# A change to a kernel

A Trainium2 kernel in raw Bass. Each change is traced through the code before it is run; then its result is given, and at the end why.

## The inputs

From the reference program:

~~~python
kernel_name = 'mk_adaln_d2_jaxref_r8_f4f94f'
~~~

The reference program's inputs, by name, type and shape:

~~~text
L0_attn_hidden_states: float32 [8, 512, 128]
L0_attn_Wq: float32 [128, 1024]
L0_attn_Wk: float32 [128, 256]
L0_attn_Wv: float32 [128, 256]
L0_attn_Wo: float32 [1024, 128]
L0_ffn_gate_w: float32 [8, 128]
L0_ffn_w1: float32 [8, 128, 512]
L0_ffn_w2: float32 [8, 512, 128]
L0_c: float32 [8, 128]
L0_wmod: float32 [128, 768]
L1_attn_w_q: float32 [128, 128]
L1_attn_w_k: float32 [128, 128]
L1_attn_w_v: float32 [128, 128]
L1_attn_w_o: float32 [128, 128]
L1_attn_rel_emb: float32 [65, 8]
L1_ffn_W1: float32 [8, 128, 512]
L1_ffn_b1: float32 [8, 512]
L1_ffn_W2: float32 [8, 512, 128]
L1_ffn_b2: float32 [8, 128]
L1_ffn_Wr: float32 [128, 8]
L1_ffn_br: float32 [8]
L1_c: float32 [8, 128]
L1_wmod: float32 [128, 768]
~~~

## The kernel

This version passes the check below. Parts that the changes do not touch are left out, as marked.

~~~python
from contextlib import ExitStack
import concourse.bass as bass
import numpy as np
from concourse import mybir
F32 = mybir.dt.float32
BF16 = mybir.dt.bfloat16
U32 = mybir.dt.uint32
ALU = mybir.AluOpType
ACT = mybir.ActivationFunctionType
AX = mybir.AxisListType
P = 128
B, S, D = 8, 512, 128
NT = S // P
BANK = 512
H0, KV0, HD0 = 16, 4, 64
PAIRS = H0 // 2
H1, HD1 = 16, 8
RMAX = 32
# ... lines 19 to 24 stand in the diff
HALF = 4
EPS = 1e-5
NEG = -1e30
BAND_E0 = P + CH
BAND_W = BAND_E0 + P
KP = KV0 // 2
VW = KV0 * HD0
CW = 3 * P
NU = H0 // GRP * NT
MAX, BV, AUX, CTX = 4, 5, 6, 7
# ... lines 35 to 38 left out
PARTS_K, PARTS_Q = (0, 0, 1, 1, 0, 2), (0, 1, 0, 1, 2, 0)
# ... lines 40 to 42 left out
NG = H1 // GRP
# ... lines 44 to 46 left out
QUAD = 32
QG = P // QUAD
QC = CH // QG
TABLES1 = 2 * S + 4 * D + BAND_W + (NCH + 2) * P + 1 + HD1
FOLDS = QG * QUAD + QC + QC * QC
SLOTS = 256
TILES = 2 * B * S // SLOTS + E - 1
TILES_OF = B * S // SLOTS
# ... lines 55 to 63 left out
        self.engine, self.seen = engine, {}
    def wait_ge(self, sem, value):
        if value > self.seen.get(sem.name, 0):
            self.engine.wait_ge(sem, value)
            self.seen[sem.name] = value
# ... lines 69 to 79 left out
        self.of = of
# ... lines 81 to 95 left out
def rope_tables(seq, dim, pick_even):
    inv = 1.0 / np.float32(10000.0) ** (np.arange(0, dim, 2, dtype=np.float32) / np.float32(dim))
    ang = np.arange(seq, dtype=np.float32)[:, None] * inv.astype(np.float32)[None, :]
    cos, sin = np.cos(ang), np.sin(ang)
    if pick_even:
        cos = np.concatenate([cos, cos], -1)[:, 0::2]
        sin = np.concatenate([sin, sin], -1)[:, 0::2]
    sign = np.where(np.arange(dim) % 2 == 0, 1.0, -1.0)[:, None]
    return np.repeat(cos.T, 2, 0).astype(np.float32), (sign * np.repeat(sin.T, 2, 0)).astype(np.float32)
SWAP = [p ^ 1 for p in range(32)]
def shape_constants():
    c0, s0 = rope_tables(S, HD0, True)
    c1, s1 = rope_tables(S, HD1, False)
    p = np.arange(P)
    out = {
# ... lines 111 to 117 stand in the diff
    fold = np.zeros((P, QG, QUAD), np.float32)
    fold[p, p // QUAD, p % HD1] = 1.0
    out["folds"] = np.concatenate([
        fold.reshape(P, -1), p[:, None] // HD1 % QC == np.arange(QC)[None, :],
        np.tile(np.eye(QC).reshape(1, -1), (P, 1))], 1).astype(np.float32)
    out["before"] = (p[:, None] < p[None, :]).astype(np.float32)
    n = np.arange(NT)
    out["table2"] = np.concatenate([
        np.tile(np.arange(E) * B * S + 1, (P, NT)),
        (np.arange(2)[:, None] * B * S + n[None, :] * P).reshape(1, -1) + p[:, None],
        np.tile(np.arange(TILES_OF) * SLOTS, (P, 1)),
        np.tile(np.arange(TILES), (P, 1))], 1).astype(np.float32)
    empty = np.zeros((SLOTS, ROW), np.uint32)
    empty[:, D] = 2 * B * S
    out["empty"] = empty.view(np.float32)
    keep = np.ones((P, NT * E), np.float32)
# ... lines 134 to 136 left out
def band_index():
    i = np.arange(CH)[:, None]
    e = np.arange(BAND_W)[None, :] - BAND_E0
    return np.clip(e - i, -RMAX, 0) + RMAX
def build(nc, t, out):
    ctx = ExitStack()
    with ctx:
        def sb(name, shape, dt=F32):
            return ctx.enter_context(nc.sbuf_tensor(name, shape, dt))
        def semaphore(name):
            return ctx.enter_context(nc.semaphore(name))
        psum = ctx.enter_context(nc.psum_tensor("psum", [P, 8, BANK], F32))
# ... lines 149 to 153 left out
        ident = sb("ident", [P, P])
        ident_bf = sb("ident_bf", [P, P], BF16)
        neg_ident = sb("neg_ident", [P, P], BF16)
        ones_bf = sb("ones_bf", [P, P], BF16)
        ones_col = sb("ones_col", [P, QUAD])
        folds = sb("folds", [P, FOLDS])
        fold = folds[:, 0:QG * QUAD].rearrange("p (t d) -> p t d", t=QG)
        own_query = folds[:, QG * QUAD:QG * QUAD + QC]
        own_copy = folds[:, QG * QUAD + QC:].rearrange("p (a j) -> p a j", a=QC)
        causal = sb("causal", [P, P], BF16)
        modc = sb("modc", [P, 2, B])
        mod_e = sb("mod_e", [P, 2, B])
# ... lines 166 to 172 stand in the diff
        rope_a = sb("rope_a", [P, 2, S])
        rope_b = sb("rope_b", [P, 2, S])
        raw = sb("raw", [P, 2, S])
        ctx_sum = sb("ctx_sum", [P, 2, 2, BANK])
        gmax = sb("gmax", [P, NT])
# ... lines 178 to 189 left out
        def carve(shape, restart=False):
            if restart:
                Arena.at = 0
            n = int(np.prod(shape))
# ... lines 194 to 227 left out
        y_at = back_at + 10 * BANK + NT * GRP
# ... lines 229 to 234 left out
        Arena.at = tables_at
# ... lines 236 to 241 left out
        scratch = [arena[:, select_at:select_at + SELECT], prob[:, 0, 0:SELECT]]
        prob1, qx = [], prob[:, :, :].rearrange("p z (h s) -> p z h s", h=GRP)
# ... lines 244 to 246 left out
        gm = [a.rearrange("p (c w h j) -> p c w h j", c=NCH, w=2, h=GRP)
              for a in (carve([BANK // 2]), rope_b[:, 1, 0:BANK // 2])]
        Arena.at = back_at
        prob1.append(carve([4, BANK]))
        prob1.append(carve([6, BANK]))
        ctx_recip = carve([NT * GRP])
        assert Arena.at == y_at
        part = place(part_at, [2, 3, S // 2]).bitcast(BF16)
        v_head = place(fetched_at, [2, NT * H1, QUAD])
        assert acc_end <= tables_at - QC * S
        q_copies = arena[:, tables_at - QC * S:tables_at].rearrange("p (a s) -> p a s", a=QC)
        qf = rope_a[:, 1, :]
        ctx_grp = ctx_sum[:, 0, 0, :]
# ... lines 260 to 265 stand in the diff
            small[:, 2 * E + k * NT * E:2 * E + (k + 1) * NT * E].rearrange("p (n e) -> p n e", n=NT)
            for k in range(1, 9))
        rw = [rw0, rw1]
        ngt = small[:, 2 * E + 9 * NT * E:2 * E + 9 * NT * E + NT]
        class Left:
            at = 0
        def leave(shape):
            n = int(np.prod(shape))
# ... lines 274 to 290 left out
        earlier = leave([P // 2]).bitcast(BF16)
# ... lines 292 to 295 left out
        high, low = leave([NT]), leave([NT])
# ... lines 297 to 299 left out
        more = lists[:, 0:E * TILES_OF].rearrange("p (e k) -> p e k", e=E)
# ... lines 301 to 310 left out
        Arena.at = H1 * S + S
        y_sum = carve([2, SLOTS // P, D])
        y_out = carve([SENT, SLOTS // P, D])
        both = carve([B, 2, NT, D])
        parts_dram = nc.dram_tensor("qk_parts", (B, 2, P, 3, S), BF16, kind="Internal").ap()
        q_dram = nc.dram_tensor("q_copies", (B, QUAD, H1, S), F32, kind="Internal").ap()
# ... lines 317 to 323 left out
        def y_of(r):
            g, x = divmod(r, E)
# ... lines 326 to 333 left out
        def scores_of(u):
            i, k0 = u["i"], u["k0"]
            banks = 1 + i // 2
            a = psum[:, k0:k0 + 2 * banks, :].rearrange("p (z k) c -> p z (k c)", z=2)[:, :, 0:(i + 1) * 2 * P]
            return a.rearrange("p z (j c) -> p z j c", c=2 * P)
        def prob_of(u):
            a = prob[:, u["n"] % 2, 0:(u["i"] + 1) * BANK]
# ... lines 341 to 498 left out
        for b in range(B):
# ... lines 500 to 520 left out
            if b == HALF + 1:
                places = [(1, behind), (2, between), (5, behind), (5, behind), (6, between), (7, behind), (9, behind),
                          (9, behind), (10, between), (11, behind)]
                for k, f in enumerate(select(0)):
                    at, where = places[k % len(places)]
# ... lines 526 to 542 left out
        def keys_out(b, at=0):
            add("parts_out", what="key", b=b, at=at)
        def queries_out(b, at=0):
            add("parts_out", what="query", b=b, at=at)
        def copy_out(b, a, at=0):
            add("copy_out", b=b, a=a, at=at)
        def stack(what, b, r, at=0):
            add("stack", what=what, b=b, r=r, at=at)
        def qload(a, q, at=0):
# ... lines 552 to 770 left out
        d_ident, d_c, d_wmod, d_x0, d_x, d_w0, d_wo, d_w1, d_first, d_zero, d_router, d_fill, d_table2 = (
            semaphore(n) for n in ("d_ident", "d_c", "d_wmod", "d_x0", "d_x", "d_w0", "d_wo", "d_w1", "d_first", "d_zero",
                                   "d_router", "d_fill", "d_table2"))
        d_ff0 = [semaphore(f"d_ff0_{x}") for x in range(HALF)]
        d_ff0 += [d_ff0[HALF - 1]] * (E - HALF)
        d_rows = [semaphore(f"d_rows{h}") for h in range(2)]
        d_fetched = [[semaphore(f"d_fetched{f}_{x}") for x in range(E)] for f in range(2)]
        d_added = [semaphore(f"d_added{b}") for b in range(B)]
        d_acc = [semaphore(f"d_acc{z}") for z in range(ABUFS)]
        d_parts = {w: semaphore(f"d_parts_{w}") for w in ("key", "query")}
        d_qf = semaphore("d_qf")
        d_qx = [semaphore(f"d_qx{z}") for z in range(2)]
        d_stack = [{w: semaphore(f"d_stack_{w}{z}") for w in ("key", "query")} for z in range(2)]
        d_out = [semaphore(f"d_out{b}") for b in range(B)]
        d_sent = [semaphore(f"d_sent{z}") for z in range(2)]
        d_pack = [semaphore(f"d_pack{z}") for z in range(PACKS)]
        d_got = [semaphore(f"d_got{z}") for z in range(SENT)]
        d_y = [semaphore(f"d_y{z}") for z in range(SENT)]
        d_both = [semaphore(f"d_both{b}") for b in range(B)]
        tables_ready, row_ready, tiles_ready = (semaphore(n) for n in ("tables_ready", "row_ready", "tiles_ready"))
        turn2_full, got_ready, up2_full, hid2_done, down2_full, y2_drained, y2_ready, out_ready = (
            semaphore(n) for n in ("turn2_full", "got_ready", "up2_full", "hid2_done", "down2_full", "y2_drained",
                                   "y2_ready", "out_ready"))
        meet = semaphore("meet")
        mod_exp, silu_ready, mod_full, mod_ready, consts_ready = (
            semaphore(n) for n in ("mod_exp", "silu_ready", "mod_full", "mod_ready", "consts_ready"))
        aux_full, aux_drained, pool_done, dve_chain = (
# ... lines 798 to 803 stand in the diff
        colmax_ready = {"v": colmax_dve, "a": colmax_act}
        scored1, colmax1_dve, colmax1_act, max_full, max_done, shifted1, prob1_ready = (
            semaphore(n) for n in ("scored1", "colmax1_dve", "colmax1_act", "max_full", "max_done", "shifted1",
                                   "prob1_ready"))
        colmax1_ready = {"v": colmax1_dve, "a": colmax1_act}
        bv_full, bv_done, folded, ctx1_drained = (
            semaphore(n) for n in ("bv_full", "bv_done", "folded", "ctx1_drained"))
        r_shift, r_exp, router_done, e_shift, e_exp, rw_ready = (
            semaphore(n) for n in ("r_shift", "r_exp", "router_done", "e_shift", "e_exp", "rw_ready"))
        rows_full, xin_done, up_full, hid_done, down_full, y_done = (
            semaphore(n) for n in ("rows_full", "xin_done", "up_full", "hid_done", "down_full", "y_done"))
        band_ready, slots_chosen = (semaphore(n) for n in ("band_ready", "slots_chosen"))
# ... lines 816 to 823 left out
        with nc.Block() as block:
            @block.sync
            def _(sp):
                w = Waits(sp)
                sp.dma_start(xn[:, 0:NT, :], x_tok[:, 0:NT, :]).then_inc(d_x0, 16)
                sp.dma_start(ident[:, :], t["ident"]).then_inc(d_ident, 16)
# ... lines 830 to 833 left out
                sp.dma_start(causal_f, t["causal"]).then_inc(d_x, 16)
# ... lines 835 to 838 left out
                for h in range(2):
                    sp.dma_start(added_rows[h].rearrange("(b r) d -> b r d", b=HALF),
                                 t["zeros"].unsqueeze(0).to_broadcast([HALF, S, D])).then_inc(d_zero, 16)
                for e in range(E + 1):
                    sp.dma_start(sent_tiles[e * TILES_OF:(e + 1) * TILES_OF],
                                 t["empty"].unsqueeze(0).to_broadcast([TILES_OF, SLOTS, ROW])).then_inc(d_fill, 16)
                for s in order.steps:
# ... lines 846 to 887 left out
                    elif s.kind == "stack":
                        b, what, r = s["b"], s["what"], s["r"]
                        which, pp, stack = ((0, PARTS_K[r], k_st) if what == "key" else (1, PARTS_Q[r], q_st))
# ... lines 891 to 900 left out
                    elif s.kind == "qload":
# ... lines 902 to 908 left out
                        sp.dma_start(qx[QUAD * q:QUAD * (q + 1), a % 2, :, q * P:(q + 1) * P],
                                     q_dram[b, :, GRP * g:GRP * (g + 1), q * P:(q + 1) * P]).then_inc(d_qx[a % 2], 16)
# ... lines 911 to 946 left out
            def _(pe):
                w = Waits(pe)
                def mm(o, lhsT, rhs, start, stop=True):
                    return pe.matmul(o, lhsT, rhs, start=start, stop=stop, skip_group_check=True)
# ... lines 951 to 966 left out
                def down2(t2):
                    w.wait_ge(y2_drained, t2 - 1)
                    for c in range(FC):
                        w.wait_ge(hid2_done, FC * t2 + c + 1)
                        for h in range(SLOTS // P):
                            ins = mm(psum[:, 5 + 2 * (t2 % 2), h * P:(h + 1) * P], hid1[:, t2 % 2, c, h * P:(h + 1) * P],
# ... lines 973 to 981 left out
                def modulation(rows):
                    for n, (L, j) in enumerate(rows):
                        ins = mm(psum[:, CTX, (L * 6 + j) * B:(L * 6 + j + 1) * B], wmod[:, L, j * D:(j + 1) * D],
                                 modc[:, L, :], start=(L + j == 0))
                    ins.then_inc(mod_full, 1)
                for s in order.steps:
# ... lines 988 to 990 left out
                    elif k == "xload":
# ... lines 992 to 995 left out
                        for n in range(NT):
                            ins = pe.transpose(psum[:, b % 4, n * P:(n + 1) * P], xn[:, b * NT + n, :], ident[:, :])
# ... lines 998 to 1004 left out
                    elif k == "tokens":
# ... lines 1006 to 1009 left out
                        for n in range(NT):
                            ins = pe.transpose(psum[:, AUX, n * P:(n + 1) * P],
                                               xT[:, b * S + n * P:b * S + (n + 1) * P], ident[:, :])
                        ins.then_inc(aux_full, 1)
                    elif k == "norm":
# ... lines 1015 to 1017 left out
                        for n in range(NT):
                            ins = pe.transpose(psum[:, AUX, n * P:(n + 1) * P], tok[:, n, :], ident[:, :])
                        ins.then_inc(aux_full, 1)
                    elif k == "project":
# ... lines 1022 to 1028 left out
                        mm(psum[:, AUX, :], weight, hT[:, b % 2 if L else 0, :], True).then_inc(aux_full, 1)
                    elif k == "value0":
                        w.wait_ge(aux_drained, max(s.aux, drained(normed_h[0, "a", s["b"]])))
                        for n in (2 * s["half"], 2 * s["half"] + 1):
                            ins = mm(psum[:, AUX, (n % 2) * 256:(n % 2 + 1) * 256], hT[:, 0, n * P:(n + 1) * P], wv,
                                     start=(n % 2 == 0))
                        ins.then_inc(aux_full, 1)
                    elif k == "scores":
# ... lines 1037 to 1042 left out
                                                 rotated[0, "key", b, m].pool))
                        for j in range(i + 1):
                            for par in range(2):
                                rows = slice(HD0 * par, HD0 * (par + 1))
                                mm(scores_of(u)[:, par, j, :].rearrange("p (a q) -> p a q", a=2),
# ... lines 1048 to 1056 stand in the diff
                        n = u["n"]
                        by, value = cm_at[n]
# ... lines 1059 to 1079 stand in the diff
                        b, m, i, n = (u[x] for x in ("b", "m", "i", "n"))
                        w.wait_ge(prob_ready, n + 1)
                        w.wait_ge(aux_drained, drained(value_of[b, 1]))
                        w.wait_ge(ctx_drained, n)
                        w.wait_ge(max0_done, min(n + 3, UNITS))
                        for j in range(i + 1):
                            for c in range(3):
                                for h in range(GRP):
                                    d0 = HD0 * (2 * m + h // 2) + QUAD * c
                                    ins = mm(psum[QUAD * h:QUAD * (h + 1), CTX, c * P:(c + 1) * P],
                                             v0[b % 2][:, j, d0:d0 + QUAD] if c < 2 else ones_col[:, :],
                                             prob_of(u)[:, h // 2, j, h % 2 * P:(h % 2 + 1) * P], start=(j + c == 0))
                        ins.then_inc(ctx_full, 1)
                    elif k == "scores1":
                        u = s["u"]
                        b, g, i, h0, nh, n = (u[x] for x in ("b", "g", "i", "h0", "nh", "n"))
                        W = nh * P
# ... lines 1097 to 1101 left out
                        mm(slot(n)[:, i * W:(i + 1) * W], ident_bf[:, :],
                           causal[:, :].unsqueeze(1).to_broadcast([P, nh, P]), True)
                        for j in range(i + 1):
                            for a in range(nh):
                                h = GRP * g + h0 + a
                                mm(slot(n)[:, j * W + a * P:j * W + (a + 1) * P],
# ... lines 1108 to 1110 left out
                        for r in range(4):
                            for q, c, before in band_round(r, i):
                                keys = slice(QUAD * q, QUAD * (q + 1))
                                ins = mm(chunk(slot(n)[keys, (i - before) * W:(i - before + 1) * W], c).rearrange(
# ... lines 1115 to 1119 left out
                    elif k == "maxima1":
# ... lines 1121 to 1126 left out
                        for a in range(u["nh"]):
                            ins = mm(psum[:, MAX, a * P:(a + 1) * P], colmax[:, n % 2, a * P:(a + 1) * P],
                                     ident_bf[:, :], start=(a == 0))
                        ins.then_inc(max_full, 1)
                    elif k == "shift1":
                        u = s["u"]
                        i, nh, n = u["i"], u["nh"], u["n"]
                        W = nh * P
                        w.wait_ge(max_done, n + 1)
                        for j in range(0, i + 1, BANK // W):
                            nj = min(BANK // W, i + 1 - j)
                            for a in range(nh):
                                for q in range(QG):
                                    keys = slice(QUAD * q, QUAD * (q + 1))
                                    ins = mm(slot(n)[keys, j * W:(j + nj) * W].rearrange("p (j c) -> p j c", j=nj)[
                                                 :, :, a * P:(a + 1) * P],
                                             rowmax[:, n % 2, a:a + 1].to_broadcast([P, QUAD]),
                                             neg_ident[:, :].unsqueeze(1).to_broadcast([P, nj, P]), False)
                        ins.then_inc(shifted1, 1)
                    elif k == "bv":
                        G, r, half = s["G"], s["r"], s["half"]
# ... lines 1148 to 1150 left out
                        for c in range(NCH // 2 * half, NCH // 2 * (half + 1)):
                            for before in range(2 if c < 2 else 1):
                                ws = slice(0, 2) if r or not before else slice(1, 2)
                                for q in range(QG):
                                    rows = slice(QUAD * q, QUAD * (q + 1))
# ... lines 1156 to 1194 left out
                    elif k == "sel_load":
                        half = s["half"]
                        rows = HALF * E
                        w.wait_ge(router_done, HALF * (half + 1))
# ... lines 1199 to 1204 left out
                    elif k == "sel_transposed":
                        rows = HALF * E
                        area = scratch[s["half"]]
                        w.wait_ge(slots_chosen, s["half"] + 1)
                        w.wait_ge(aux_drained, s.aux)
                        pe.transpose(psum[:, AUX, 0:rows], area[0:rows, S:S + CAP], ident[0:rows, 0:rows])
                        pe.transpose(psum[:, AUX, rows:2 * rows], area[0:rows, S + 2 * CAP:S + 3 * CAP],
                                     ident[0:rows, 0:rows]).then_inc(aux_full, 1)
# ... lines 1213 to 1276 left out
                    elif k == "finish1":
                        w.wait_ge(aux_drained, max(s.aux, drained(back1_of[s["b"]])))
                        mm(psum[:, AUX, :], wo1, ctx1T, True).then_inc(aux_full, 1)
# ... lines 1280 to 1320 left out
            def _(act):
# ... lines 1322 to 1336 left out
                for s in order.steps:
# ... lines 1338 to 1365 left out
                    elif k == "value0":
                        b, half = s["b"], s["half"]
# ... lines 1368 to 1372 left out
                    elif k == "scores" and s["u"]["i"] == 0:
# ... lines 1374 to 1377 left out
                        act.copy(colmax[:, n % 2, :].rearrange("p (z c) -> p z c", z=2),
                                 scores_of(u)[:, :, 0, :]).then_inc(colmax_act, 1)
# ... lines 1380 to 1387 left out
                    elif k == "scores1" and s["u"]["i"] == 0:
# ... lines 1389 to 1391 left out
                        act.copy(colmax[:, n % 2, :], slot(n)[:, 0:BANK]).then_inc(colmax1_act, 1)
                    elif k == "exp1":
                        u = s["u"]
                        G, i, h0, nh, n = (u[x] for x in ("G", "i", "h0", "nh", "n"))
                        W = nh * P
# ... lines 1397 to 1404 left out
                    elif k == "drain1":
                        G = s["G"]
# ... lines 1407 to 1409 left out
                        act.copy(ctx_grp, psum[:, CTX, :]).then_inc(ctx1_drained, 1)
                    elif k == "values":
# ... lines 1412 to 1416 left out
                        act.copy(ctx_sum[:, 0, n % 2, 0:CW], psum[:, CTX, 0:CW]).then_inc(ctx_drained, 1)
# ... lines 1418 to 1450 left out
                    elif k == "gains":
                        w.wait_ge(aux_full, s.aux + 1)
                        act.copy(gain[:, 4 * s["half"]:4 * s["half"] + 4, :],
# ... lines 1454 to 1470 left out
            def _(dve):
# ... lines 1472 to 1477 left out
                def tile(t2):
# ... lines 1479 to 1483 left out
                    dve.tensor_tensor(y_sum[:, t2 % 2, :, :],
                                      psum[:, 5 + 2 * (t2 % 2), 0:SLOTS].rearrange("p (s d) -> p s d", d=D),
                                      pack[:, t2 % PACKS, 2 * F + FC:PACK].unsqueeze(1).to_broadcast(
# ... lines 1487 to 1489 left out
                    for h in range(SLOTS // P):
                        ins = dve.tensor_scalar(y_out[:, z, h, :], y_sum[:, t2 % 2, h, :], got[:, z, h, D + 1:D + 2],
                                                None, ALU.mult)
                    ins.then_inc(y2_ready, 1)
                def tile_list(n, rows, taken, last):
                    no = tile_no[:, 0:n]
                    chain.mark(dve.tensor_tensor(more, rows.unsqueeze(2).to_broadcast([1, E, TILES_OF]),
                                                 full_tiles.unsqueeze(1).to_broadcast([1, E, TILES_OF]), ALU.is_gt))
                    chain.wait()
                    chain.mark(dve.tensor_reduce(tiles_of, more, AX.X, ALU.add))
                    chain.mark(dve.memset(passed[:, 0, :], 1.0))
                    chain.wait()
                    if last:
                        chain.mark(dve.tensor_tensor(tiles_of, tiles_of, used[:, 0:E], ALU.subtract))
                        chain.wait()
                    chain.mark(dve.tensor_tensor_scan(tiles_to, passed[:, 0, :], tiles_of, 0.0, ALU.mult, ALU.add))
                    chain.mark(dve.tensor_copy(weight, tiles_of))
                    chain.wait()
                    if last:
                        chain.mark(dve.tensor_tensor(weight, weight, used[:, 0:E], ALU.add))
                        chain.wait()
                        chain.mark(dve.tensor_tensor(weight, weight, used[:, 1:E + 1], ALU.subtract))
                    chain.mark(dve.tensor_tensor(
                        passed[:, 0:n, :], no.unsqueeze(2).to_broadcast([1, n, E]),
                        tiles_to.unsqueeze(1).to_broadcast([1, n, E]), ALU.is_ge))
                    chain.wait()
                    chain.mark(dve.tensor_reduce(tile_expert[:, 0:n], passed[:, 0:n, :], AX.X, ALU.add))
                    chain.wait()
                    chain.mark(dve.tensor_tensor(passed[:, 0:n, :], passed[:, 0:n, :],
                                                 weight.unsqueeze(1).to_broadcast([1, n, E]), ALU.mult))
                    chain.mark(dve.tensor_copy(expert_no[:, taken:taken + n], tile_expert[:, 0:n]))
                    chain.wait()
                    chain.mark(dve.tensor_reduce(tile_first[:, 0:n], passed[:, 0:n, :], AX.X, ALU.add))
                    chain.mark(dve.scalar_tensor_tensor(tile_unit[:, 0:n], tile_expert[:, 0:n], float(TILES_OF), no,
                                                        ALU.mult, ALU.add))
                    chain.wait()
                    if last:
                        chain.mark(dve.tensor_scalar(tile_unit[:, 0:n], tile_unit[:, 0:n], used[:, 0:1], None, ALU.add))
                        chain.wait()
                    dve.tensor_tensor(unit_no[:, taken:taken + n], tile_unit[:, 0:n], tile_first[:, 0:n],
                                      ALU.subtract).then_inc(tiles_ready, 1)
                dve.memset(ones_bf[:, :], 1.0)
                dve.memset(ones_col[:, :], 1.0)
                for s in order.steps:
                    k = s.kind
                    if k == "barrier":
                        meet_all(dve, s)
                    elif k == "silu":
                        w.wait_ge(mod_exp, 1)
                        chain.mark(dve.tensor_scalar(mod_e[:, :, :], mod_e[:, :, :], 1.0, None, ALU.add))
                        chain.wait()
                        chain.mark(dve.reciprocal(mod_e[:, :, :], mod_e[:, :, :]))
                        chain.wait()
                        dve.tensor_tensor(modc[:, :, :], modc[:, :, :], mod_e[:, :, :], ALU.mult).then_inc(silu_ready, 1)
# ... lines 1544 to 1549 stand in the diff
                        dve.tensor_copy(mod[:, 0, SH_A, :], psum[:, CTX, 0:n])
                        dve.tensor_scalar(mod[:, 0, SC_A, :], psum[:, CTX, n:n + B], 1.0, None, ALU.add).then_inc(
                            mod_ready, 1)
                    elif k == "mod_signs":
                        n = GA_A * B
                        w.wait_ge(mod_full, 2)
                        chain.mark(dve.tensor_copy(mod[:, :, :, :].rearrange("p a b c -> p (a b c)")[:, n:],
                                                   psum[:, CTX, n:12 * B]))
# ... lines 1558 to 1560 left out
                        for n, j in enumerate((GA_A, GA_B)):
                            g, sgn, mag = mod[:, :, j, :], modg[:, :, n, 0, :], modg[:, :, n, 1, :]
                            chain.mark(dve.tensor_scalar(sgn, g, 0.0, 2.0, ALU.is_ge, ALU.mult))
                            chain.wait()
                            dve.tensor_scalar(sgn, sgn, -1.0, None, ALU.add)
                            chain.mark(dve.tensor_scalar(mag, g, -1.0, None, ALU.mult))
                            chain.wait()
                            chain.mark(dve.tensor_tensor(mag, mag, g, ALU.max))
                            chain.wait()
                            chain.mark(dve.tensor_scalar(mag, mag, 0.25, None, ALU.max))
                            chain.wait()
# ... lines 1572 to 1578 stand in the diff
                        if L == 0 and which == "a":
                            w.wait_ge(d_x if b else d_x0, XREST if b else 16)
                        else:
                            w.wait_ge(aux_drained, drained(tokened[L, which, b]))
                        for n in range(NT):
# ... lines 1584 to 1589 left out
                    elif k == "center":
# ... lines 1591 to 1595 left out
                        for n in range(NT):
                            ins = dve.tensor_scalar(tok[:, n, :], tok[:, n, :], moments[:, n, 0:1], rstd[:, n:n + 1],
                                                    ALU.subtract, ALU.mult)
                        ins.then_inc(normed, 1)
                    elif k == "project" and not s["L"] and s["b"] == 0:
# ... lines 1601 to 1605 left out
                        dve.tensor_tensor(rope_a[:, z, :], raw[:, z, :], rope0[:, 0, :], ALU.mult).then_inc(rot_a, 1)
# ... lines 1607 to 1617 left out
                    elif k == "scores":
                        u = s["u"]
                        i, n = u["i"], u["n"]
                        if i:
                            w.wait_ge(max0_full, n - 1)
                            w.wait_ge(scored, n + 1)
                            dve.tensor_reduce(colmax[:, n % 2, :].rearrange("p (z c) -> p z c", z=2),
                                              scores_of(u).rearrange("p z j c -> p z c j"),
                                              AX.X, ALU.max).then_inc(colmax_dve, 1)
                    elif k == "maxima":
                        n = s["u"]["n"]
# ... lines 1629 to 1635 stand in the diff
                        dve.reciprocal(ctx_sum[:, 0, n % 2, 2 * P:CW], ctx_sum[:, 0, n % 2, 2 * P:CW]).then_inc(recip, 1)
                    elif k == "out_proj":
                        b, i = s["b"], s["i"]
                        cols = slice(b * S + i * P, b * S + (i + 1) * P)
                        w.wait_ge(aux_full, s.aux + 1)
                        dve.scalar_tensor_tensor(xT[:, cols], psum[:, AUX, 0:P], mod[:, 0, GA_A, b:b + 1], xT[:, cols],
                                                 ALU.mult, ALU.add).then_inc(aux_drained, 1)
                    elif k == "router0":
                        b = s["b"]
                        w.wait_ge(aux_drained, drained(s))
                        chain.mark(dve.tensor_reduce(gmax[:, :], gexp[:, :, :], AX.X, ALU.max))
                        chain.wait()
                        dve.tensor_tensor(gexp[:, :, :], gexp[:, :, :], gmax[:, :].unsqueeze(2).to_broadcast([P, NT, E]),
                                          ALU.subtract).then_inc(r_shift, 1)
                        w.wait_ge(r_exp, b + 1)
                        chain.mark(dve.tensor_reduce(gsum[:, :], gexp[:, :, :], AX.X, ALU.add))
# ... lines 1652 to 1654 left out
                        dve.tensor_tensor(prob_tok[:, :, b, :], gexp[:, :, :],
                                          gsum[:, :].unsqueeze(2).to_broadcast([P, NT, E]),
                                          ALU.mult).then_inc(router_done, 1)
                    elif k.startswith("sel_"):
                        half = s["half"]
                        rows = HALF * E
                        area = scratch[half][0:rows]
                        work, gates, token_f = area[:, 0:S], area[:, S:S + CAP], area[:, S + 2 * CAP:S + 3 * CAP]
                        token = area[:, S + CAP:S + 2 * CAP].bitcast(U32)
                        if k == "sel_load":
                            if half:
                                w.wait_ge(ctx_full, UNITS)
                            w.wait_ge(aux_full, s.aux + 1)
                            dve.tensor_copy(work, psum[0:rows, AUX, :]).then_inc(aux_drained, 1)
                            w.wait_ge(aux_drained, drained(s))
                        elif k == "sel_eight":
                            eight = slice(8 * s["r"], 8 * s["r"] + 8)
# ... lines 1672 to 1677 left out
                        else:
# ... lines 1679 to 1683 left out
                            dve.tensor_copy(slot_token[:, half * rows:(half + 1) * rows], psum[:, AUX, rows:2 * rows])
                            dve.tensor_copy(slot_gate[:, half * HALF:(half + 1) * HALF, :].rearrange("p b e -> p (b e)"),
                                            psum[:, AUX, 0:rows]).then_inc(aux_drained, 1)
                    elif k == "x1":
                        b = s["b"]
                        cols = slice(b * S, (b + 1) * S)
                        w.wait_ge(aux_full, s.aux + 1)
                        dve.scalar_tensor_tensor(xT[:, cols], psum[:, AUX, :], mod[:, 0, GA_B, b:b + 1], xT[:, cols],
                                                 ALU.mult, ALU.add).then_inc(aux_drained, 1)
                    elif k == "down0":
                        r = s["r"]
                        g, x = divmod(r, E)
# ... lines 1696 to 1700 left out
                        dve.tensor_tensor(y_of(r).rearrange("p (b d) -> p b d", b=TWO),
                                          psum[:, 4 + r % 2, 0:TWO * D].rearrange("p (b d) -> p b d", b=TWO),
                                          slot_gate[:, g * TWO:(g + 1) * TWO, x].unsqueeze(2).to_broadcast(
                                              [P, TWO, D]), ALU.mult).then_inc(y_done, 1)
                    elif k == "first_place":
# ... lines 1706 to 1708 left out
                        dve.tensor_scalar(band, band, rel0_col[:, 0:1], None, ALU.subtract).then_inc(band_ready, 1)
# ... lines 1710 to 1726 left out
                    elif k == "scores1" and s["u"]["i"]:
                        u = s["u"]
                        i, n = u["i"], u["n"]
                        W = u["nh"] * P
                        w.wait_ge(max_full, n - 1)
                        w.wait_ge(scored1, n + 1)
                        dve.tensor_reduce(colmax[:, n % 2, 0:W],
                                          slot(n)[:, 0:(i + 1) * W].rearrange("p (j c) -> p c j", c=W),
                                          AX.X, ALU.max).then_inc(colmax1_dve, 1)
                    elif k == "maxima1":
# ... lines 1737 to 1740 left out
                        dve.tensor_reduce(rowmax[:, n % 2, 0:nh],
                                          psum[:, MAX, 0:nh * P].rearrange("p (h k) -> p h k", k=P),
                                          AX.X, ALU.max).then_inc(max_done, 1)
                    elif k == "own":
# ... lines 1745 to 1747 left out
                        dve.tensor_tensor(gm[s["r"]].rearrange("p c w h j -> p (c w h) j"),
                                          band_values.rearrange("p c w h j -> p (c w h) j"),
                                          own_query.unsqueeze(1).to_broadcast([P, BANK // 2 // QC, QC]),
                                          ALU.mult).then_inc(bv_done, 1)
                    elif k == "turn":
# ... lines 1753 to 1757 left out
                        dve.tensor_tensor(ctx_tok[:, :, GRP * g:GRP * (g + 1), :],
                                          psum[:, AUX, :].rearrange("p (n h c) -> p n h c", n=NT, h=GRP)[:, :, :, 0:HD1],
                                          ctx_recip.rearrange("p (n h) -> p n h", n=NT).unsqueeze(3).to_broadcast(
                                              [P, NT, GRP, HD1]), ALU.mult).then_inc(aux_drained, 1)
                    elif k == "finish1":
# ... lines 1763 to 1765 left out
                        dve.scalar_tensor_tensor(xT[:, cols], psum[:, AUX, :], mod[:, 1, GA_A, b:b + 1], xT[:, cols],
                                                 ALU.mult, ALU.add).then_inc(aux_drained, 1)
                    elif k == "router1":
                        w.wait_ge(d_router, 48)
                        w.wait_ge(aux_full, s.aux + 1)
                        dve.tensor_tensor(sc, psum[:, AUX, 0:NT * E].rearrange("p (n e) -> p n e", n=NT),
                                          br_row.unsqueeze(1).to_broadcast([P, NT, E]), ALU.add).then_inc(aux_drained, 1)
# ... lines 1773 to 1787 left out
                    elif k == "chosen1":
# ... lines 1789 to 1794 left out
                        dve.tensor_tensor(ex, sc, top[:, :, 0:1].to_broadcast([P, NT, E]), ALU.subtract).then_inc(
                            e_shift, 1)
                    elif k == "weights1":
# ... lines 1798 to 1809 left out
                        dve.tensor_tensor(rw[b % 2], ex, ngt.unsqueeze(2).to_broadcast([P, NT, E]), ALU.mult).then_inc(
# ... lines 1811 to 2020 left out
def kernel(**inputs):
# ... lines 2022 to 2024 left out
    rows = np.arange(H0 * HD0).reshape(KP, 2, 2, 2, 2, QUAD)
# ... lines 2026 to 2051 left out
~~~

## The check

Each version is built for the chip and then run in the instruction-level simulator with its race detector on. The run must end, and the outputs must be finite and agree with the reference within bounds. A version can fail by a data race, a semaphore race, a deadlock, NaN or inf, wrong values, a read of memory that it has not written, or a refusal by the build. The simulator fills memory that was never written with NaN and refuses most reads of bytes that still belong to an earlier tile. The race detector takes semaphore waits and drains, with what follows from them, as order. Queue order serves between TensorE's matmuls and transposes, except in the row-tile case below; on another engine it does not order a compute instruction's write after an earlier compute instruction's read, whatever the distance. It also counts as data races, when nothing orders them, two engines on one PSUM bank and 32-partition quadrant, reads included; two matmuls from different row tiles of one tiling mode into one bank and quadrant; and two Pool instructions in which different Q7 cores both read or both write the same 16 partitions, the cores being counted from each operand's start partition. A wait on an engine's compute instruction covers its earlier compute instructions. Most reads of SBUF or PSUM bytes last written under another tensor's name are refused, padding included.

## Change 1, to the kernel above

~~~diff
--- before.py
+++ after.py
@@ -19,6 +19,7 @@
 CH = 16
 NCH = P // CH
 GRP = 4
+HQ = P // 2
 E, F = 8, 512
 FC = F // P
 CAP = 2 * S // E
@@ -111,7 +112,8 @@
         "rope0": np.stack([np.tile(c0, (P // HD0, 1)), np.tile(s0, (P // HD0, 1))], 1),
         "rope1": np.stack([np.tile(c1, (P // HD1, 1)), np.tile(s1, (P // HD1, 1))], 1),
         "ident": np.eye(P, dtype=np.float32),
-        "causal": np.where(p[:, None] <= p[None, :], 0.0, NEG).astype(np.float32),
+        "causal": np.stack([np.where(p[:, None] <= p[None, :], 0.0, NEG)] + [
+            np.where(p[:, None] % HQ + HQ * half >= p[None, :], 0.0, -NEG) for half in range(2)], 1).astype(np.float32),
         "first_token": (np.arange(HALF * E)[:, None] // E * S).astype(np.float32),
         "zeros": np.zeros((S, D), np.float32),
     }
@@ -166,7 +168,7 @@
         mod = sb("mod", [P, 2, 6, B])
         modg = sb("modg", [P, 2, 2, 2, B])
         prob = sb("prob", [P, 2, 4 * BANK])
-        causal_f = prob[:, 0, 0:P]
+        causal_f = prob[:, 0, 0:3 * P].rearrange("p (a c) -> p a c", a=3)
         colmax = sb("colmax", [P, 2, BANK], BF16)
         rowmax = sb("rowmax", [P, 2, GRP], BF16)
         hT = sb("hT", [P, 2, S])
@@ -260,6 +262,9 @@
         ctx_tok = ctx_sum[:, 1, 0, :].rearrange("p (n h d) -> p n h d", n=NT, h=H1)
         rest = ctx_sum[:, 0, 1, :]
         xn1 = ctx_sum[:, 1, 1, :].rearrange("p (n d) -> p n d", n=NT)
+        spread = ctx_sum[:, 1, 0, :].bitcast(BF16)[:, 0:2 * GRP * HQ].rearrange("p (z h q) -> p z h q", z=2, h=GRP)
+        neg_half = ctx_sum[:, 1, 1, 0:HQ // 2].bitcast(BF16)
+        later_keys = ctx_sum[:, 1, 1, HQ // 2:HQ // 2 + P].bitcast(BF16).rearrange("p (a c) -> p a c", a=2)
         small = raw[:, 1, :]
         wr, br_row, keep = small[:, 0:E], small[:, E:2 * E], small[:, 2 * E:2 * E + NT * E]
         sc, gt, eq1, cum1, ex, rw0, rw1, top = (
@@ -798,6 +803,7 @@
             semaphore(n) for n in ("aux_full", "aux_drained", "pool_done", "dve_chain"))
         x_full, x_loaded, moments_ready, normed, rot_a, swapped, key_rest = (
             semaphore(n) for n in ("x_full", "x_loaded", "moments_ready", "normed", "rot_a", "swapped", "key_rest"))
+        rowmax_made = semaphore("rowmax_made")
         scored, colmax_dve, colmax_act, max0_full, max0_done, shifted, prob_ready, ctx_full, ctx_drained, recip = (
             semaphore(n) for n in ("scored", "colmax_dve", "colmax_act", "max0_full", "max0_done", "shifted",
                                    "prob_ready", "ctx_full", "ctx_drained", "recip"))
@@ -1048,9 +1054,13 @@
                                    kT[z][rows, m, j * P:(j + 1) * P], qT[z][rows, 2 * q:2 * q + 2, i * P:(i + 1) * P],
                                    start=(j % 2 == 0))
                         w.wait_ge(consts_ready, 1)
-                        for par in range(2):
-                            ins = mm(scores_of(u)[:, par, i, :], ident_bf[:, :],
-                                     causal[:, :].unsqueeze(1).to_broadcast([P, 2, P]), False)
+                        for half in range(2):
+                            for par in range(2):
+                                rows = slice(HQ * par, HQ * (par + 1))
+                                ins = mm(scores_of(u)[:, par, i, :].rearrange("p (a q) -> p a q", a=2)[
+                                             :, :, HQ * half:HQ * (half + 1)],
+                                         later_keys[rows, half, :],
+                                         neg_half[rows, :].unsqueeze(1).to_broadcast([HQ, 2, HQ]), False)
                         ins.then_inc(scored, 1)
                     elif k == "maxima":
                         u = s["u"]
@@ -1059,21 +1069,25 @@
                         w.wait_ge(colmax_ready[by], value)
                         w.wait_ge(ctx_drained, n - 2)
                         w.wait_ge(max0_done, n)
-                        for h in range(GRP):
-                            ins = mm(psum[:, CTX, h * P:(h + 1) * P], colmax[:, n % 2, h * P:(h + 1) * P],
-                                     ident_bf[:, :], start=(h == 0))
+                        for x in range(GRP):
+                            a, half = divmod(x, 2)
+                            for quad in range(GRP):
+                                par, low = divmod(quad, 2)
+                                at = (2 * par + a) * P + half * HQ + low * QUAD
+                                ins = mm(psum[QUAD * quad:QUAD * (quad + 1), CTX, x * P:(x + 1) * P],
+                                         colmax[:, n % 2, at:at + QUAD], ident_bf[:, :], start=(x == 0))
                         ins.then_inc(max0_full, 1)
                     elif k == "shift":
                         u = s["u"]
                         i, n = u["i"], u["n"]
                         w.wait_ge(max0_done, n + 1)
-                        for h in range(GRP):
-                            par, a = divmod(h, 2)
-                            for j in range(0, i + 1, 2):
-                                nj = min(2, i + 1 - j)
-                                ins = mm(scores_of(u)[:, par, j:j + nj, a * P:(a + 1) * P],
-                                         rowmax[:, n % 2, h:h + 1].to_broadcast([P, P]),
-                                         neg_ident[:, :].unsqueeze(1).to_broadcast([P, nj, P]), False)
+                        for j in range(0, i + 1, 2):
+                            nj = min(2, i + 1 - j)
+                            for par in range(2):
+                                rows = slice(HQ * par, HQ * (par + 1))
+                                ins = mm(scores_of(u)[:, par, j:j + nj, :].rearrange("p j (x q) -> p j x q", q=HQ),
+                                         ones_bf[rows, :],
+                                         spread[rows, n % 2, :, :].unsqueeze(1).to_broadcast([HQ, nj, GRP, HQ]), False)
                         ins.then_inc(shifted, 1)
                     elif k == "values":
                         u = s["u"]
@@ -1544,6 +1558,7 @@
                         w.wait_ge(d_ident, 16)
                         dve.tensor_copy(ident_bf[:, :], ident[:, :])
                         dve.tensor_scalar(neg_ident[:, :], ident[:, :], -1.0, None, ALU.mult)
+                        dve.scalar_tensor_tensor(neg_half, ident[:, 0:HQ], -1.0, ident[:, HQ:P], ALU.mult, ALU.subtract)
                     elif k == "mod_first":
                         n = SC_A * B
                         w.wait_ge(mod_full, 1)
@@ -1572,7 +1587,8 @@
                             ins = dve.tensor_tensor(g, sgn, mag, ALU.mult)
                         ins.then_inc(mod_ready, 1)
                         w.wait_ge(d_x, XREST)
-                        dve.tensor_copy(causal[:, :], causal_f).then_inc(consts_ready, 1)
+                        dve.tensor_copy(causal[:, :], causal_f[:, 0, :])
+                        dve.tensor_copy(later_keys, causal_f[:, 1:3, :]).then_inc(consts_ready, 1)
                     elif k == "stat":
                         L, which, b = s["L"], s["which"], s["b"]
                         tok, _, _, _ = tokens_of(L, which, b)
@@ -1629,7 +1645,11 @@
                         w.wait_ge(max0_full, n + 1)
                         w.wait_ge(shifted, n - 1)
                         dve.tensor_reduce(rowmax[:, n % 2, :], psum[:, CTX, :].rearrange("p (h k) -> p h k", h=GRP),
-                                          AX.X, ALU.max).then_inc(max0_done, 1)
+                                          AX.X, ALU.max).then_inc(rowmax_made, 1)
+                        w.wait_ge(rowmax_made, n + 1)
+                        dve.tensor_tensor(
+                            spread[:, n % 2, :, :], rowmax[:, n % 2, :].unsqueeze(2).to_broadcast([P, GRP, HQ]),
+                            neg_half.unsqueeze(1).to_broadcast([P, GRP, HQ]), ALU.mult).then_inc(max0_done, 1)
                     elif k == "late":
                         n = s["u"]["n"]
                         w.wait_ge(ctx_drained, n + 1)
~~~

### Trace

1. The hunks in order.
- `HQ = 64`.
- `causal` becomes [128, 3, 128]; planes 1 and 2 hold 0 or +1e30.
- `causal_f` widens to `prob[:, 0, 0:384]`.
- New bf16 views: `spread` in `ctx_sum[:, 1, 0]`, `neg_half` and `later_keys` in `ctx_sum[:, 1, 1]`.
- New semaphore `rowmax_made`.
- `scores`: the mask becomes four matmuls with K = 64, from partitions 0 or 64.
- `maxima` on TensorE: 16 matmuls with M = 32 into bank CTX. `shift`: matmuls with K = 64, `ones_bf` against `spread`.
- VectorE writes `neg_half`.
- VectorE writes `causal` and `later_keys` before `consts_ready`.
- VectorE `maxima`: reduce, wait on `rowmax_made`, product into `spread`, then `max0_done`.

2. Sizes. The DMA `dma_start(causal_f, t["causal"])` has [128, 3, 128] on both sides. `spread` takes 512 bf16, words 0 to 255 of `ctx_sum[:, 1, 0]`. `neg_half` takes words 0 to 31 of `ctx_sum[:, 1, 1]`; `later_keys` takes words 32 to 159, 256 bf16, so [128, 2, 128]. The layer-0 context buffers are `ctx_sum[:, 0, n % 2]`, disjoint from these. Everything stays under the tensor name `ctx_sum`.

3. Do the views collide with `ctx_tok` and `xn1`? Those are the layer-1 users of the same bytes; `ctx_tok` is written in `turn`. A `barrier` step with `meet_all` exists; its place in the order, and whether any other layer-0 use of `ctx_sum[:, 1]` exists, lies in lines left out. The printed lines show no layer-0 access there besides the new ones.

4. Values of `neg_half`: `(-1 * ident[:, 0:64]) - ident[:, 64:128]`, so entry [p, q] is -1 where p % 64 == q. Both SBUF inputs start at partition 0, so the split-quadrant hang cannot arise. The write follows `wait_ge(d_ident, 16)`. TensorE reads it after `wait_ge(consts_ready, 1)`, raised by a later VectorE instruction, and a wait on an engine's compute instruction covers its earlier compute instructions. This holds if the step comes before `mod_signs`, as it is printed. VectorE's own read follows `wait_ge(rowmax_made, n + 1)`, which covers the write as well.

5. Mask values. out[k, (a, q)] = sum over r of later_keys[r, half, k] times -delta(r % 64 == q) = -later_keys[q, half, k]. That is 0 where q + 64·half >= k and -1e30 otherwise. The column is query 64·half + q, so keys after the query are masked, as before. The `% HQ` makes rows 64 to 127 a copy for par = 1. Products of 1e30 with 0 are finite.

6. Row tiles in the mask. `scores_of` puts z = 0 in banks k0 onward and z = 1 `banks` further: for i = 0, banks k0 and k0+1; for i = 3, k0, k0+1 and k0+2, k0+3. Rows `HQ * par` write only plane `par`, the same pairing as the score matmuls with `rows = slice(HD0 * par, ...)`. So row tile 0 keeps to its banks and row tile 64 to the others within a unit. `start=False` adds onto columns whose bits the score matmuls set: j = 0 clears the bank, j = 1 overwrites and sets its own columns.

7. Row tiles across units. Can bank X take row tile 0 in one unit and row tile 64 in a later one? With `banks` changing from 1 to 2, it could, if such units shared a `k0`. Before, the score matmuls of the earlier unit were the last 64-row writers; now the shift matmuls are. The bank is read by the exp after `shifted`, and `values` waits `prob_ready >= n + 1`. The later scores must wait for that exp, since they overwrite its input, and so come after the shift. That wait stands in lines left out, but the bank reuse already needed it, as ScalarE and TensorE share the bank.

8. TensorE `maxima`. For x = 0: a = 0, half = 0; quad 0 reads `at` = 0, quad 1 reads 32, quad 2 reads 256, quad 3 reads 288. For x = 3, quad 3: `at` = 3·128 + 64 + 32 = 480, ending at 512, in bounds. `colmax` is laid out (z, a, q), so head 2·par + a starts at (2·par + a)·128. Output partition 64·par + 32·low + r holds head (par, a), query 64·half + 32·low + r, with keys along the columns. K = 128 for all, so these are column tiles only. `start=(x == 0)` clears each quadrant once; x = 1 to 3 find clear bits and overwrite.

9. Shift values. `rowmax[p, x]` is the maximum for head (p // 64, a), query 64·half + p % 64. `spread[p, x, q]` = -rowmax[p, x] where p % 64 == q. Summing rows of half `par` with ones gives -rowmax[64·par + q, x] on every key partition. The columns (x q) with x = 2a + half equal a·128 + 64·half + q, matching the score layout. For i = 3: j = 0, 2, nj = 2, 512 columns, one bank each. For i = 2: j = 2 has nj = 1. Scores are finite, and every query has key 0 unmasked, so no inf meets a zero.

10. Operand shape. The moving operand [64, nj, 4, 64] has three free dims, one with step 0. The Trainium skill, page "SBUF — State Buffer", describes operands as a 4-D layout with partitions from dim 0 alone, which this respects. Stationary and moving both start at partition 64·par and are bf16. The output view has three free dims of unit inner step. `ones_bf` is memset at the head of the VectorE queue, covered through `max0_done`.

11. Semaphores. `rowmax_made` rises once per unit; n = 0 waits for 1, just raised by the reduce. `max0_done` still rises once per unit, now later on the same engine, so TensorE's `wait_ge(max0_done, n)` and the `values` wait still cover the read of CTX. One semaphore more: the total depends on lines left out; the printed ones come to roughly 130.

12. Write after read on `spread[:, n % 2]`: the reader is the shift of unit n-2, and `wait_ge(shifted, n - 1)` covers it. `rowmax[:, n % 2]` is now read by VectorE's product at n-2 and rewritten by the reduce at n; queue order does not serve here. The product raises `max0_done` to n-1, the shift n-2 waits for `max0_done >= n-1` and raises `shifted` to n-1, and VectorE waits for that. The chain orders them.

13. `causal_f` against the first write of `prob[:, 0]`: the exp follows `shifted`, which follows `consts_ready`, raised by the last copy and covering both reads.

14. Weighing. Values, bounds and semaphore counts close. The riskiest new access is the 64-row shift and mask into score banks; it is closed by `rows = slice(HQ * par, ...)` paired with `scores_of(u)[:, par]`. The remaining exposure is the aliasing of `ctx_sum[:, 1]` with layer 1 and a builder limit on the broadcast operand, neither shown as a fault in the printed lines. The version is expected to pass.

Verdict before the run: it passes the check (chance of passing: 77 in 100).

### Result

The version passed the check. It also gave the right result on a Trainium2 chip.

## Why change 1 passed

A near version failed with a data race:

~~~text
PsumBankConflict: PSUM bank conflict (core 0): PE WRITE(psum) and the earlier PE WRITE(psum) both use PSUM bank 1, partitions 0-31, and nothing orders them: the earlier instruction is PE instruction #64 and engine PE is only synchronized with PE instructions through #55. PSUM collision: two Tensor Engine matmuls from different row tiles (stationary operands at SBUF partitions 0 and 64, tiling mode 64x128) write the same PSUM bank quadrant (partitions 0-127 and 0-127) without ordering. The PE array runs different row tiles of one tiling mode concurrently; on trn2 this is NRT error 1004 (PSUM_COLLISION) at 4 or more fp32 columns per matmul and silently wrong sums at 1-2 columns.
[cut]
~~~

From that version to this one (the hunks that bear on the fault; 4 others are left out):

~~~diff
--- before.py
+++ after.py
@@ -113,6 +113,6 @@
         "rope1": np.stack([np.tile(c1, (P // HD1, 1)), np.tile(s1, (P // HD1, 1))], 1),
         "ident": np.eye(P, dtype=np.float32),
-        "causal": np.stack([np.where(p[:, None] <= p[None, :], 0.0, NEG),
-                            np.where(p[:, None] >= p[None, :], 0.0, -NEG)], 1).astype(np.float32),
+        "causal": np.stack([np.where(p[:, None] <= p[None, :], 0.0, NEG)] + [
+            np.where(p[:, None] % HQ + HQ * half >= p[None, :], 0.0, -NEG) for half in range(2)], 1).astype(np.float32),
         "first_token": (np.arange(HALF * E)[:, None] // E * S).astype(np.float32),
         "zeros": np.zeros((S, D), np.float32),
@@ -265,5 +265,5 @@
         spread = ctx_sum[:, 1, 0, :].bitcast(BF16)[:, 0:2 * GRP * HQ].rearrange("p (z h q) -> p z h q", z=2, h=GRP)
         neg_half = ctx_sum[:, 1, 1, 0:HQ // 2].bitcast(BF16)
-        later_keys = ctx_sum[:, 1, 1, HQ // 2:HQ // 2 + P // 2].bitcast(BF16)
+        later_keys = ctx_sum[:, 1, 1, HQ // 2:HQ // 2 + P].bitcast(BF16).rearrange("p (a c) -> p a c", a=2)
         small = raw[:, 1, :]
         wr, br_row, keep = small[:, 0:E], small[:, E:2 * E], small[:, 2 * E:2 * E + NT * E]
@@ -1055,9 +1055,11 @@
                                    start=(j % 2 == 0))
                         w.wait_ge(consts_ready, 1)
-                        for half, par in ((0, 0), (1, 1), (1, 0), (0, 1)):
-                            rows = slice(HQ * half, HQ * (half + 1))
-                            ins = mm(scores_of(u)[:, par, i, :].rearrange("p (a q) -> p a q", a=2)[:, :, rows],
-                                     later_keys[rows, :],
-                                     neg_half[rows, :].unsqueeze(1).to_broadcast([HQ, 2, HQ]), False)
+                        for half in range(2):
+                            for par in range(2):
+                                rows = slice(HQ * par, HQ * (par + 1))
+                                ins = mm(scores_of(u)[:, par, i, :].rearrange("p (a q) -> p a q", a=2)[
+                                             :, :, HQ * half:HQ * (half + 1)],
+                                         later_keys[rows, half, :],
+                                         neg_half[rows, :].unsqueeze(1).to_broadcast([HQ, 2, HQ]), False)
                         ins.then_inc(scored, 1)
                     elif k == "maxima":
@@ -1068,7 +1070,11 @@
                         w.wait_ge(ctx_drained, n - 2)
                         w.wait_ge(max0_done, n)
-                        for h in range(GRP):
-                            ins = mm(psum[:, CTX, h * P:(h + 1) * P], colmax[:, n % 2, h * P:(h + 1) * P],
-                                     ident_bf[:, :], start=(h == 0))
+                        for x in range(GRP):
+                            a, half = divmod(x, 2)
+                            for quad in range(GRP):
+                                par, low = divmod(quad, 2)
+                                at = (2 * par + a) * P + half * HQ + low * QUAD
+                                ins = mm(psum[QUAD * quad:QUAD * (quad + 1), CTX, x * P:(x + 1) * P],
+                                         colmax[:, n % 2, at:at + QUAD], ident_bf[:, :], start=(x == 0))
                         ins.then_inc(max0_full, 1)
                     elif k == "shift":
@@ -1076,22 +1082,11 @@
                         i, n = u["i"], u["n"]
                         w.wait_ge(max0_done, n + 1)
-                        for swapped_banks in range(2 if i >= 2 else 0):
-                            for j in range(0, i + 1, 2):
-                                nj = min(2, i + 1 - j)
-                                for half in range(2):
-                                    par = half ^ swapped_banks
-                                    rows = slice(HQ * half, HQ * (half + 1))
-                                    ins = mm(scores_of(u)[:, par, j:j + nj, :].rearrange(
-                                                 "p j (a q) -> p a j q", a=2)[:, :, :, rows],
-                                             ones_bf[rows, :],
-                                             spread[rows, n % 2, 2 * par:2 * par + 2, :].unsqueeze(2).to_broadcast(
-                                                 [HQ, 2, nj, HQ]), False)
-                        for h in range(GRP if i < 2 else 0):
-                            par, a = divmod(h, 2)
-                            for j in range(0, i + 1, 2):
-                                nj = min(2, i + 1 - j)
-                                ins = mm(scores_of(u)[:, par, j:j + nj, a * P:(a + 1) * P],
-                                         rowmax[:, n % 2, h:h + 1].to_broadcast([P, P]),
-                                         neg_ident[:, :].unsqueeze(1).to_broadcast([P, nj, P]), False)
+                        for j in range(0, i + 1, 2):
+                            nj = min(2, i + 1 - j)
+                            for par in range(2):
+                                rows = slice(HQ * par, HQ * (par + 1))
+                                ins = mm(scores_of(u)[:, par, j:j + nj, :].rearrange("p j (x q) -> p j x q", q=HQ),
+                                         ones_bf[rows, :],
+                                         spread[rows, n % 2, :, :].unsqueeze(1).to_broadcast([HQ, nj, GRP, HQ]), False)
                         ins.then_inc(shifted, 1)
                     elif k == "values":
~~~

The deciding rule is stated by the Trainium skill, page "PSUM — Partial Sum Buffer", and by the message, which agree. Matmuls from different row tiles of one tiling mode may not write one PSUM bank and quadrant unordered, and queue order does not order them.

The score matmuls already write plane `par` of `scores_of(u)` from `rows = slice(HD0 * par, ...)`, and the two planes lie in different banks. The new mask and shift keep that pairing through `rows = slice(HQ * par, HQ * (par + 1))`. Within a unit, each score bank therefore sees one 64-row tile.

The near version chose rows by query half: `for half, par in ((0, 0), (1, 1), (1, 0), (0, 1))`. Its third matmul writes plane 0 from partition 64, with no wait after writes to plane 0 from partition 0. That fits "stationary operands at SBUF partitions 0 and 64". It is likely the reported pair, as the mask precedes the shift in each unit; `k0` is not printed. Its shift, `par = half ^ swapped_banks`, breaks the pairing as well for i >= 2.

The pairing is made possible by `p[:, None] % HQ`, which repeats the mask in both partition halves, and by `maxima`, which places the maxima of plane `par` on partitions from 64·par. The base kernel's mask and shift used all 128 rows.

The trace in hindsight. Step 6 decided it by pairing `rows = slice(HQ * par, ...)` with plane `par` in the mask; step 14 extended this to the shift. The recount confirms `at` = 480 ending at 512, `later_keys` at words 32 to 159, and 134 fixed-count semaphores against "roughly 130".

Steps 3, 4, 7 and 11 rested on left-out lines: the barrier's place, the step order, the wait before a score bank is reused, and the semaphore total. The pass settles these. It also settles the two doubts of step 14, the aliasing of `ctx_sum[:, 1]` with layer 1 and the builder's acceptance of the broadcast operand.

To carry over. When a change turns 128-row matmuls into 64-row ones that write PSUM, list for each bank the start partition of every stationary operand that writes it. Each bank and quadrant must see one row tile of that tiling mode between semaphore waits that cover the earlier matmuls, or explicit drains.
